# A change to a kernel

A Trainium2 kernel in raw Bass. Each change is traced through the code before it is run; then its result is given, and at the end why.

## The inputs

The reference program's inputs, by name, type and shape:

~~~text
L0_attn_x: float32 [4, 1024, 256]
L0_attn_Wq: float32 [256, 256]
L0_attn_bq: float32 [256]
L0_attn_Wk: float32 [256, 64]
L0_attn_bk: float32 [64]
L0_attn_Wv: float32 [256, 64]
L0_attn_bv: float32 [64]
L0_attn_Wc: float32 [64, 64]
L0_attn_We: float32 [64, 64]
L0_attn_Wo: float32 [256, 256]
L0_attn_bo: float32 [256]
L0_attn_gamma: float32 [256]
L0_attn_beta: float32 [256]
L0_ffn_W_r: float32 [256, 256]
L0_ffn_W_k: float32 [256, 256]
L0_ffn_W_v: float32 [256, 256]
L0_ffn_mu_r: float32 [256]
L0_ffn_mu_k: float32 [256]
~~~

## The kernel

This version passes the check below. Parts that the changes do not touch are left out, as marked.

~~~python
from contextlib import ExitStack
import numpy as np
import concourse.bass as bass
from concourse import mybir
P = 128
ALU = mybir.AluOpType
ACT = mybir.ActivationFunctionType
F32 = mybir.dt.float32
F32R = mybir.dt.float32r
AX_X = mybir.AxisListType.X
LN_EPS = 1e-5
DEN_EPS = 1e-6
def build(nc, x, wq, bq, wk, bk, wv, bv, wc, we, wo, bo, gamma, beta, w_r, w_k, w_v, mu_r, mu_k, out):
    NB, S, D = x.shape
    NC = S // P
    KD = D // P
    G, HD = 4, 16
    KV = G * HD
    HALF = P // 2
    T = NB * P
    XBUF, SLOTS = 3, 6
# ... lines 22 to 24 left out
    with ExitStack() as ctx:
        def sb(name, *shape):
            return ctx.enter_context(nc.sbuf_tensor(name, [P, *shape], F32))
        def pair(name, *shape):
            return [sb(f"{name}{i}", *shape) for i in range(2)]
        def sem(name):
            return ctx.enter_context(nc.semaphore(name))
        def bank(name, *shape):
            return ctx.enter_context(nc.psum_tensor(name, [P, *shape], F32))
        def flat(t):
            names = "abcd"[:len(t.shape) - 1]
            return t[:] if len(names) == 1 else t[:].rearrange(f"p {' '.join(names)} -> p ({' '.join(names)})")
# ... lines 37 to 41 left out
        ps_y = bank("ps_y", 512)
        x0, x1, x2 = bank("ps_x0", 512), bank("ps_x1", 512), bank("ps_x2", 512)
        z0, z1, z2, z3 = (ps_z[:, g, :] for g in range(G))
# ... lines 45 to 50 left out
        neg_one, neg_half, ln_eps = sb("neg_one", NB), sb("neg_half", NB), sb("ln_eps", NB)
        wait_carrier = sb("wait_carrier", 1)
        wc_in, we_in, bkv_col = sb("wc_in", 64), sb("we_in", 64), sb("bkv_col", 2)
        wcT, cewe = sb("wcT", 64), sb("cewe", KV)
# ... lines 55 to 58 left out
        wq_sb, wo_sb = sb("wq_sb", KD, 2, P), sb("wo_sb", 2, D)
# ... lines 60 to 62 left out
        x2_tok = [sb(f"x2_tok{i}", NB, D) for i in range(3)]
        stats0, mv0, rstd0, neg_mean0, nbias0 = sb("stats0", NB, 6), sb("mv0", NB, 2), sb("rstd0", NB), sb("neg_mean0", NB), sb("nbias0", NB)
        aT = sb("aT", KD, T)
        eq, qf = sb("eq", 2, T), pair("qf", 2, T)
        kb, ek, kf = sb("kb", NB, KV), sb("ek", NB, KV), sb("kf", NB, G, 2, HD)
        v_half, v_pad = sb("v_half", NB, 2, KV), pair("v_pad", NB, 2, G, 2, HD)
# ... lines 69 to 79 left out
        aT_p, wq_p = ([ctx.enter_context(nc.sbuf_tensor(f"{name}_{part}", [P, *shape], F32R)) for part in ("high", "low")]
# ... lines 81 to 83 left out
        s_aTh, s_aTl, wq_split = sem("aT_high"), sem("aT_low"), sem("wq_split")
# ... lines 85 to 89 left out
        stats2, mv2, rstd2, neg_mean2, nbias2 = sb("stats2", NB, 6), sb("mv2", NB, 2), sb("rstd2", NB), sb("neg_mean2", NB), sb("nbias2", NB)
        zT, dz = sb("zT", KD, NB, P + 1), sb("dz", KD, NB, P)
# ... lines 92 to 95 left out
        wkvT, bkv_lhs = view(k_act, 0, 2, D), view(k_act, 2 * D, 2, P)
# ... lines 97 to 99 left out
        wq_ready, out_stored, x_loaded = sem("wq_ready"), [sem(f"out_stored{i}") for i in range(2)], [sem(f"x_loaded{i}") for i in range(XBUF)]
        pool_link, pool_const, dve_const, bias_lhs = sem("pool_link"), sem("pool_const"), sem("dve_const"), sem("bias_lhs")
        prep_ps, prep_sb, ffn_w_ps, ffn_w_sb = sem("prep_ps"), sem("prep_sb"), sem("ffn_weights_ps"), sem("ffn_weights_ready")
        s_st0, s_rs0, s_nb0, s_a, s_xb, s_ab = (
            sem("stats0_done"), sem("rstd0_done"), sem("nbias0_ready"), sem("a_ready"), sem("xbeta_ready"), sem("abo_ready"))
        s_aT_ps, s_aT, s_q_ps, s_nq, s_eq, s_qf = (
            sem("aT_ps"), sem("aT_ready"), sem("q_ps"), sem("negq"), sem("expq"), sem("qf_ready"))
        s_kv_ps, s_kv, s_ek, s_ekm, s_kf, s_vh, s_vp = (
# ... lines 108 to 112 left out
        s_sc, s_pr, s_o, s_oT = sem("scores_ps"), sem("probs_ready"), sem("o_ps"), sem("oT_ready")
        s_y_ps, s_y, s_st1, s_rs1, s_t, s_x2 = (
            sem("y_ps"), sem("y_ready"), sem("stats1_done"), sem("rstd1_done"), sem("t_ready"), sem("x2_ready"))
        s_st2, s_rs2, s_nb2, s_z = sem("stats2_done"), sem("rstd2_done"), sem("nbias2_ready"), sem("z_ready")
        s_zT_ps, s_zcar, s_zT, s_dz, s_xk, s_xr = (
# ... lines 118 to 124 left out
        LAST = NC - 1
# ... lines 126 to 134 left out
        row_loads = [(dst[:], v.partition_broadcast(P)) for v, dst in ((bo, bo_bc), (beta, beta_bc), (gamma, gamma_bc))]
        row_loads += [(wo_sb[32 * g:32 * g + 32, :, :], wo[64 * g:64 * g + 64, :].rearrange("(a m) n -> m a n", a=2))
                      for g in range(G)]
# ... lines 138 to 144 stand in the diff
            def load(n):
                if n >= XBUF:
                    sp.wait_ge(s_xb, n - XBUF + 1)
# ... lines 148 to 179 left out
        def _(pool):
            PL = nc.gpsimd
# ... lines 182 to 186 left out
            def rstd(dst, mv, done, value):
                PL.tensor_tensor(dst[:], mv[:, :, 1], ln_eps[:], ALU.add).then_inc(done, 1)
                pool.wait_ge(done, value)
                PL.tensor_tensor(dst[:], dst[:], neg_half[:], ALU.pow).then_inc(done, 1)
            def scale_and_bias(n, mv, neg_mean, dst, nbias, stats_done, done, bias_done):
                pool.wait_ge(stats_done, 8 * n + 8)
                PL.tensor_tensor(neg_mean[:], mv[:, :, 0], neg_one[:], ALU.mult).then_inc(bias_done, 1)
# ... lines 194 to 206 left out
            def scale_residual(m):
                for b in range(NB + 1):
                    if b < NB:
                        pool.wait_ge(s_n1, b + 1)
                        PL.tensor_tensor(y_tok[:, b, :], y_tok[:, b, :], gamma_bc[:], ALU.mult).then_inc(s_t, 1)
                    if b:
                        pool.wait_ge(s_t, b)
                        PL.tensor_tensor(x2_tok[m % 3][:, b - 1, :], y_tok[:, b - 1, :], xb_tok[m % 2][:, b - 1, :],
                                         ALU.add).then_inc(s_x2, 1)
            def second_norm(m):
                if m >= 1:
                    pool.wait_ge(s_z, 4 * m)
                scale_and_bias(m, mv2, neg_mean2, rstd2, nbias2, s_st2, s_rs2, s_nb2)
            def add_bo(n):
# ... lines 221 to 223 left out
                PL.tensor_tensor(abo_tok[n % 2][:], a_tok[n % 2][:], bo_bc[:].unsqueeze(1).to_broadcast([P, NB, D]),
                                 ALU.add).then_inc(s_ab, 1)
            def add_beta(n):
                if n >= 2:
                    pool.wait_ge(s_x2, 4 * n - 4)
                pool.wait_ge(x_loaded[n % XBUF], x_value(n))
                PL.tensor_tensor(xb_tok[n % 2][:], x_in[n % XBUF][:], beta_bc[:].unsqueeze(1).to_broadcast([P, NB, D]),
                                 ALU.add).then_inc(s_xb, 1)
            def denominator_terms(n):
# ... lines 233 to 236 left out
                PL.tensor_tensor(prod[:], qf[n % 2][:], flat(ksum[n % 2]).unsqueeze(1).to_broadcast([P, 2, T]),
                                 ALU.mult).then_inc(s_prod, 1)
            def token_difference(m):
                for k in range(KD):
                    pool.wait_ge(s_zT, 2 * m + k + 1)
                    if m >= 1:
                        pool.wait_ge(s_xr, 2 * m - 1 + k)
                    PL.tensor_tensor(dz[:, k], zT[:, k, :, 1:P + 1], zT[:, k, :, 0:P], ALU.subtract).then_inc(s_dz, 1)
            def finish(m):
                for i in range(2):
# ... lines 247 to 249 left out
                    PL.tensor_tensor(out_tok[:, 2 * i:2 * i + 2, :], tanh_r[:, i].rearrange("p (b d) -> p b d", b=2),
                                     x2_tok[m % 3][:, 2 * i:2 * i + 2, :], ALU.add).then_inc(s_out, 1)
            def step(c):
                n, m, f = c + 1, c - 1, c - 2
                if f >= 0:
# ... lines 255 to 262 stand in the diff
                    add_beta(n)
                    denominator_terms(n)
                    second_norm(m)
                else:
# ... lines 267 to 269 left out
                    else:
                        pool.wait_ge(s_kf, 2 * n + 2)
# ... lines 272 to 285 stand in the diff
                if f >= 0:
                    finish(f)
            def finale(c):
                m, f = c - 1, c - 2
                token_difference(f)
                first_norm(m)
# ... lines 292 to 298 stand in the diff
                    pool.wait_ge(s_gl, 2 * i + 1)
                    pool.wait_ge(out_stored[i], 16 * c)
                    PL.tensor_tensor(out_tok[:, 2 * i, :], tanh_r[:, i, 0:D], x2_tok[c % 3][:, 2 * i, :],
                                     ALU.add).then_inc(s_lastp, 1)
            link(PL.memset(ident[:], 0.0))
            link(PL.affine_select(out=ident[:], in_=ident[:], compare_op=ALU.not_equal, fill=1.0, base=0,
# ... lines 305 to 312 left out
            PL.memset(neg_half[:], -0.5).then_inc(pool_const, 1)
            pool.wait_ge(pool_const, 1)
            for h in range(2):
                rows = slice(2 * h, 2 * h + 2)
                pool.wait_ge(s_var, h + 1)
                PL.tensor_tensor(rstd0[:, rows], rstd0[:, rows], neg_half[:, rows], ALU.pow).then_inc(s_rs0, 1)
            PL.tensor_tensor(neg_mean0[:], mv0[:, :, 0], neg_one[:], ALU.mult).then_inc(s_nb0, 1)
            pool.wait_ge(s_rs0, 2)
            pool.wait_ge(s_nb0, 1)
            PL.tensor_tensor(nbias0[:], neg_mean0[:], rstd0[:], ALU.mult).then_inc(s_nb0, 1)
# ... lines 323 to 329 left out
            for b in range(NB):
                rows = head_rows[32 * b:32 * b + 32, :, :].rearrange("p a (n d) -> p a n d", d=HD)
                last = PL.affine_select(out=rows, in_=rows, compare_op=ALU.not_equal, fill=1.0, base=0,
                                        pattern=[[-8, 2], [-1, 8], [0, HD]], channel_multiplier=1)
                if b < NB - 1:
                    link(last)
            last.then_inc(pool_const, 1)
# ... lines 337 to 342 stand in the diff
            add_beta(0)
            for c in range(LAST):
                step(c)
            finale(LAST)
        @block.tensor
        def _(pe):
            mm, tr = nc.tensor.matmul, nc.tensor.transpose
# ... lines 350 to 357 left out
            def keys_values(n):
                pe.wait_ge(s_aT, 2 * n + 2)
                for b in range(NB):
                    for k in range(KD):
                        last = mm(x0[:, b * P:(b + 1) * P], aT[:, k, b * P:(b + 1) * P], wkv_sb[:, k, :],
                                  start=(k == 0), stop=(k == KD - 1))
                last.then_inc(s_kv_ps, 1)
            def queries(n, a, bk_):
                for k in range(KD):
# ... lines 367 to 377 stand in the diff
            def keys_transposed(n):
                pe.wait_ge(s_kf, 2 * n + 2)
                if n >= 1:
                    pe.wait_ge(s_kd, n)
                for b in range(NB):
                    last = tr(x2[:, b * P:(b + 1) * P], kf[:, b, :, :, :], ident[:])
                last.then_inc(s_kT_ps, 1)
# ... lines 385 to 400 left out
            def spread_reciprocals(n, banks):
                pe.wait_ge(s_rden, n + 1)
                for a in range(2):
                    for b in range(NB):
                        rows = slice(32 * b, 32 * b + 32)
                        last = mm(banks[b][:, a * P:(a + 1) * P], head_rows[rows, a, :], rden[rows, :],
                                  start=True, stop=True, skip_group_check=True)
                last.then_inc(s_rb_ps, 1)
            def scores(c, b):
                if b == 0:
                    pe.wait_ge(s_kT, 2 * c + 2)
                    pe.wait_ge(s_qf, 2 * c + 2)
                    if c:
                        pe.wait_ge(s_pr, 8 * c)
                elif b == 1:
                    pe.wait_ge(s_rb, c + 1)
                else:
                    pe.wait_ge(s_pr, 8 * c + 2 * b)
                for u in range(2):
                    for g in range(G):
                        rows, t0 = slice(32 * g, 32 * g + 32), b * P + HALF * u
# ... lines 422 to 425 left out
            def outputs(c, b):
# ... lines 427 to 432 left out
                for u in range(2):
                    slot, t0 = (2 * c + u) % SLOTS, b * P + HALF * u
                    for g in range(G):
                        rows = slice(32 * g, 32 * g + 32)
# ... lines 437 to 451 left out
            def transpose_z(m, bk0, bk1):
                for b in range(NB):
                    pe.wait_ge(s_z, 4 * m + b + 1)
                    for k, bk_ in ((0, bk0), (1, bk1)):
                        last = tr(bk_[:, b * P:(b + 1) * P], z_tok[:, b, k * P:(k + 1) * P], ident[:])
                        if b == NB - 1:
                            last.then_inc(s_zT_ps, 1)
# ... lines 459 to 482 left out
            def mix_v(m, i, bk_):
                pe.wait_ge(s_ka, 2 * m + 2)
                for b in (2 * i, 2 * i + 1):
                    for k in range(KD):
                        last = mm(bk_[:, (b % 2) * D:(b % 2 + 1) * D], k_act[:, k, b * P:(b + 1) * P], wvT[:, k, :],
                                  start=(k == 0), stop=(k == KD - 1))
                last.then_inc(s_v_ps, 1)
            def mix_v_parts(m, i, bk_):
                pe.wait_ge(s_kah, ka_value(m))
                for b in (2 * i, 2 * i + 1):
                    out = bk_[:, (b % 2) * D:(b % 2 + 1) * D]
                    for k in range(KD):
                        for part in range(2):
                            mm(out, ka_p[0][:, k, b * P:(b + 1) * P], wv_p[part][:, k, :], start=(k == 0 and part == 0), stop=False)
                    if b == 0:
                        pe.wait_ge(s_kal, ka_value(m))
                    for k in range(KD):
                        last = mm(out, ka_p[1][:, k, b * P:(b + 1) * P], wv_p[0][:, k, :], start=False, stop=(k == KD - 1))
                last.then_inc(s_v_ps, 1)
# ... lines 502 to 521 left out
            def step(c):
# ... lines 523 to 531 left out
                if f >= 0:
                    pe.wait_ge(s_pr, 8 * c + 2)
                    spread_reciprocals(c, (z0, z1, z2, z3))
                    transpose_a(n, 1, (s_zT, 2 * f + 1))
                    pe.wait_ge(s_zT, 2 * f + 2)
                    out_projection(m, 0, x1)
                else:
# ... lines 539 to 546 left out
                    pe.wait_ge(s_pr, 8 * c + 2)
                    spread_reciprocals(c, (z0, z1, z2, z3))
                if m >= 0:
                    pe.wait_ge(s_aT, 2 * n + 1)
# ... lines 551 to 553 left out
                else:
                    keys_values(n)
                    scores(c, 1)
                middle_of_step(c, n, m, f)
            def first_full_step(c, n, m):
                transpose_a(n, 0, (s_kT, 2 * c + 2))
                transpose_a(n, 1, (s_den, c + 1))
# ... lines 561 to 570 stand in the diff
            def middle_of_step(c, n, m, f):
                if f >= 0:
                    pe.wait_ge(s_y, 2 * m + (1 if f else 2))
                    mix_r(f, 0, x1)
                    pe.wait_ge(s_y, 2 * m + 2)
                    mix_r(f, 1, x2)
# ... lines 577 to 597 stand in the diff
                elif m >= 0:
                    pe.wait_ge(s_y, 2 * m + 2)
                keys_transposed(n)
# ... lines 601 to 631 left out
            def finale(c):
# ... lines 633 to 635 left out
                pe.wait_ge(s_pr, 8 * c + 2)
# ... lines 637 to 647 left out
                pe.wait_ge(s_zT, 2 * f + 2)
# ... lines 649 to 654 left out
                pe.wait_ge(s_zT, 2 * f + 2)
# ... lines 656 to 663 left out
                mix_k(m, 0, z0)
                pe.wait_ge(s_rl, 2 * f + 2)
                mix_k(m, 1, z1)
                pe.wait_ge(s_th, 2 * f + 1)
                mix_r(m, 0, z2)
# ... lines 669 to 679 stand in the diff
                mix_k(c, 1, z1)
                pe.wait_ge(s_th, 2 * m + 1)
                pe.wait_ge(wr_split, 2)
                mix_r_parts(0, z2)
                pe.wait_ge(s_th, 2 * m + 2)
                mix_r_parts(1, z3)
# ... lines 686 to 699 left out
            pe.wait_ge(prep_sb, 1)
            mm(z0[0:64, 128:128 + KV], wcT[0:64, :], we_in[0:64, :], start=True, stop=True).then_inc(prep_ps, 1)
            keep_busy(3)
            for b in range(NB):
                pe.wait_ge(s_a, b + 1)
                for k, bk_ in ((0, x2), (1, x0)):
# ... lines 706 to 716 stand in the diff
                          start=True, stop=True)
            last.then_inc(prep_ps, 1)
            keep_busy(3)
            pe.wait_ge(prep_sb, 3)
            keys_values(0)
            pe.wait_ge(wq_ready, 1)
# ... lines 723 to 725 left out
            pe.wait_ge(s_kv, 2)
# ... lines 727 to 737 left out
        def _(act):
            AC = nc.scalar
            def copy(dst, src, **kw):
                return AC.activation(dst, src, ACT.Copy, **kw)
            def a_out(n, k):
# ... lines 743 to 745 left out
                copy(aT[:, k, :], (x2, x0)[k][:, :]).then_inc(s_aT, 1)
            def keys(n):
                act.wait_ge(s_kv, 2 * n + 1)
                if n >= 1:
                    act.wait_ge(s_kf, 2 * n)
                AC.activation(ek[:], kb[:], ACT.Exp).then_inc(s_ek, 1)
                act.wait_ge(s_kv, 2 * n + 2)
                copy(v_half[0:HALF, :, 0, :], v_half[0:HALF, :, 1, :]).then_inc(s_vh, 1)
            def queries(n, a, bk_):
                act.wait_ge(s_q_ps, 2 * n + a + 1)
                if n >= 1:
                    act.wait_ge(s_qf, 2 * n - 1 + a)
                AC.activation(eq[:, a, :], bk_[:, :], ACT.Relu, bias=neg_bq[:, a:a + 1], scale=-1.0).then_inc(s_nq, 1)
                act.wait_ge(s_nq, 2 * n + a + 1)
                AC.activation(eq[:, a, :], eq[:, a, :], ACT.Exp, scale=-1.0).then_inc(s_eq, 1)
            def values(n):
                act.wait_ge(s_kv, 2 * n + 2)
# ... lines 763 to 769 left out
            def double_keys(n):
                act.wait_ge(s_kf, 2 * n + 2)
                copy(kf[:, :, :, 1, :], kf[:, :, :, 0, :]).then_inc(s_kd, 1)
            def state_blocks(n):
                act.wait_ge(s_tail, n + 1)
                for u in range(2):
                    for j in range(2):
                        copy(state[:, (2 * n + 1 + u) % SLOTS, :, j, :], tail[n % 2][:, :, u, :],
                             scale=row_mask[:, j:j + 1]).then_inc(s_state, 1)
            def keys_transposed(n):
                act.wait_ge(s_ks, 4 * n + 4)
                if n >= 2:
                    act.wait_ge(s_sc, 8 * n - 8)
                for j in range(2):
                    copy(kfT[n % 2][:, :, j, :], x2[:, :].rearrange("p (r s) -> p r s", s=HALF),
                         scale=row_mask[:, j:j + 1]).then_inc(s_kT, 1)
            def reciprocals(n):
                act.wait_ge(s_rb_ps, n + 1)
# ... lines 788 to 800 stand in the diff
                act.wait_ge(s_nb1, 2 * m + 2)
                for b in range(NB):
                    AC.activation(y_tok[:, b, :], y_tok[:, b, :], ACT.Identity, bias=nbias1[:, b:b + 1],
                                  scale=rstd1[:, b:b + 1]).then_inc(s_n1, 1)
            def normalise_z(m):
                act.wait_ge(s_nb2, 2 * m + 2)
# ... lines 807 to 812 stand in the diff
                if m >= 1:
                    act.wait_ge(s_xr, 2 * m)
                copy(zT[:, :, :, 0], zT[:, :, :, P]).then_inc(s_zcar, 1)
                act.wait_ge(s_zcar, m + 1)
                for k, bk_ in ((0, bk0), (1, bk1)):
                    act.wait_ge(s_zT_ps, 2 * m + k + 1)
                    copy(zT[:, k, :, 1:P + 1], bk_[:, :].rearrange("p (b t) -> p b t", b=NB)).then_inc(s_zT, 1)
            def channel_k(m, n, bk_, parts=False):
                act.wait_ge(s_k_ps, 2 * m + n + 1)
                if m >= 1:
                    act.wait_ge(s_v_ps, 2 * m)
                AC.activation(k_act[:, n, :], bk_[:, :], ACT.Relu).then_inc(s_rl, 1)
                act.wait_ge(s_rl, 2 * m + n + 1)
                AC.activation(k_act[:, n, :], k_act[:, n, :], ACT.Square).then_inc(s_ka, 1)
                if parts:
                    act.wait_ge(s_ka, 2 * m + n + 1)
                    copy(ka_p[0][:, n, :], k_act[:, n, :]).then_inc(s_kah, 1)
# ... lines 830 to 834 left out
            def step(c):
# ... lines 836 to 839 left out
                if f >= 1:
                    reciprocals(c)
                a_out(n, 1)
                if f == 0:
                    normalise_z(0)
                    shift_z(0, x0, x2)
# ... lines 846 to 867 stand in the diff
                    gate_r(f, 1, x2)
# ... lines 869 to 882 stand in the diff
                    act.wait_ge(ffn_w_sb, 3)
                    copy(flat(wv_p[0]), flat(wvT)).then_inc(wv_split, 1)
                if m >= 1:
                    normalise_z(m)
            def finale(c):
                m, f = c - 1, c - 2
                reciprocals(c)
                shift_z(f, x1, x2)
                channel_k(f, 0, z0)
                channel_k(f, 1, z1)
                normalise_z(m)
# ... lines 894 to 901 stand in the diff
                gate_r(m, 1, z3)
                for k in range(KD):
                    act.wait_ge(s_xr, 2 * c + k + 1)
                    copy(xr_p[0][:, k, :], xr[:, k].rearrange("p b t -> p (b t)")).then_inc(s_xrh, 1)
                channel_k(c, 0, z0, True)
                channel_k(c, 1, z1, True)
# ... lines 908 to 916 left out
            copy(wkvT[0:64, :, :].rearrange("p i n -> p (i n)"), z1[0:64, :]).then_inc(prep_sb, 1)
            act.wait_ge(prep_ps, 2)
            copy(cewe[0:64, :], z0[0:64, 128:128 + KV]).then_inc(prep_sb, 1)
            act.wait_ge(q_in, Q_IN)
            for k in range(KD):
                last = copy(wq_sb[:, k, :, :].rearrange("p a (g m) -> p a g m", g=G),
                            wq_in[:, k, :].rearrange("p (g a m) -> p a g m", g=G, a=2))
            last.then_inc(wq_ready, 1)
            a_out(0, 0)
            a_out(0, 1)
# ... lines 927 to 934 stand in the diff
            act.wait_ge(s_ks, 4)
            for j in range(2):
                copy(kfT[0][:, :, j, :], x2[:, :].rearrange("p (r s) -> p r s", s=HALF),
                     scale=row_mask[:, j:j + 1]).then_inc(s_kT, 1)
            values(0)
            state_blocks(0)
            act.wait_ge(pool_const, 3)
            for c in range(LAST):
                step(c)
            finale(LAST)
        @block.vector
        def _(dve):
            V = nc.vector
# ... lines 948 to 957 stand in the diff
                if n >= 1:
# ... lines 959 to 973 stand in the diff
                dve.wait_ge(s_ekm, n + 1)
                for j in range(1 if n else 2):
                    V.scalar_tensor_tensor(out=kf[:, :, :, j, :], in0=kb[:].rearrange("p b (g d) -> p b g d", d=HD),
                                           scalar=1.0, in1=ek[:].rearrange("p b (g d) -> p b g d", d=HD),
                                           op0=ALU.add, op1=ALU.max).then_inc(s_kf, 2 if n else 1)
            def queries(n, a, bk_):
                dve.wait_ge(s_eq, 2 * n + a + 1)
                V.scalar_tensor_tensor(out=qf[n % 2][:, a, :], in0=bk_[:, :], scalar=bq_1[:, a:a + 1],
                                       in1=eq[:, a, :], op0=ALU.add, op1=ALU.max).then_inc(s_qf, 1)
            def key_sums(n):
# ... lines 984 to 986 left out
                for b in range(NB):
                    before = ksum[(n - 1) % 2][:, b, P - 1:P] if n else 0.0
                    V.tensor_tensor_scan(ksum[n % 2][:, b, :], ones[:], x2[:, b * P:(b + 1) * P], before,
                                         ALU.mult, ALU.add).then_inc(s_ks, 1)
            def states(n):
                dve.wait_ge(s_dS_ps, n + 1)
                V.tensor_tensor(tail[n % 2][:], x0[:, 0:NB * 2 * HD].rearrange("p (b u d) -> p b u d", b=NB, u=2),
                                tail[(n - 1) % 2][:, :, 1:2, :].to_broadcast([P, NB, 2, HD]), ALU.add).then_inc(s_tail, 1)
            def reciprocal(n):
# ... lines 996 to 998 left out
                V.tensor_scalar(rden[:], x0[:, 0:P], DEN_EPS, None, ALU.add).then_inc(s_den, 1)
                dve.wait_ge(s_den, n + 1)
                V.reciprocal(rden[:], rden[:]).then_inc(s_rden, 1)
            def prepare_denominators():
                dve.wait_ge(s_ks, 4)
                dve.wait_ge(s_qf, 2)
                V.tensor_tensor(prod[:], qf[0][:], flat(ksum[0]).unsqueeze(1).to_broadcast([P, 2, T]),
                                ALU.mult).then_inc(s_prod, 1)
            def mask(c, b):
# ... lines 1008 to 1010 left out
                V.tensor_tensor(probs[b % 2][:].rearrange("p g (r s) -> p g r s", s=HALF),
                                ps_z[:, :, 0:2 * P].rearrange("p g (r s) -> p g r s", s=HALF),
                                causal[:].unsqueeze(1).unsqueeze(1).to_broadcast([P, G, 4, HALF]),
                                ALU.mult).then_inc(s_pr, 2)
            def divide(c, b):
# ... lines 1016 to 1021 left out
                V.tensor_tensor(oT[c % 2][:, :, b, :].rearrange("p a (u s) -> p a u s", u=2),
                                ps_y[:, off:off + 2 * P].rearrange("p (u a s) -> p a u s", u=2, a=2),
                                rden_bc[c % 2][:, b, :, :].rearrange("p a (u s) -> p a u s", u=2), ALU.mult).then_inc(s_oT, 1)
            def add_residual(m, i, bk_):
                if i == 0:
                    dve.wait_ge(s_ab, m + 1)
                    if m >= 1:
                        dve.wait_ge(s_x2, 4 * m)
                        dve.wait_ge(s_rs1, 2 * m)
                dve.wait_ge(s_y_ps, 2 * m + i + 1)
                V.tensor_tensor(y_tok[:, 2 * i:2 * i + 2, :], bk_[:, :].rearrange("p (b d) -> p b d", b=2),
                                abo_tok[m % 2][:, 2 * i:2 * i + 2, :], ALU.add).then_inc(s_y, 1)
                dve.wait_ge(s_y, 2 * m + i + 1)
                row_stats(y_tok, stats1, s_st1, 8 * m, (2 * i, 2 * i + 1))
                if i == 1:
                    row_means(stats1, mv1, s_st1, 8 * m)
            def centre(m):
                dve.wait_ge(s_st1, 8 * m + 8)
# ... lines 1040 to 1052 stand in the diff
            def second_stats(m, rows=range(NB)):
                if m >= 1:
                    dve.wait_ge(s_nb2, 2 * m)
                dve.wait_ge(s_x2, 4 * m + rows[-1] + 1)
                row_stats(x2_tok[m % 3], stats2, s_st2, 8 * m, rows)
                if rows[-1] == NB - 1:
                    row_means(stats2, mv2, s_st2, 8 * m)
            def token_shift(m, k, dst, mu, done, read):
                if m >= 1:
                    dve.wait_ge(read, 2 * m)
# ... lines 1063 to 1072 stand in the diff
                dve.wait_ge(s_v_ps, 2 * m + i + 1)
                V.scalar_tensor_tensor(out=tanh_r[:, i, :], in0=tanh_r[:, i, :], scalar=1.0, in1=bk_[:, :],
                                       op0=ALU.add, op1=ALU.mult).then_inc(s_gt, 1)
            def step(c):
# ... lines 1077 to 1082 left out
                    norm_x(n + 1)
                if f < 0:
                    short_step(c, n, m)
# ... lines 1086 to 1094 stand in the diff
                mask(c, 1)
                keys_values(n)
                centre(m)
                key_features(n)
                low_a(n)
                second_residual(m)
# ... lines 1101 to 1112 left out
                low_part(f, 0)
                low_part(f, 1)
                reciprocal(n)
                divide(c, 3)
                gate(f, 0, x1)
# ... lines 1118 to 1124 stand in the diff
                if m >= 1:
                    dve.wait_ge(s_v_ps, 2 * m)
                V.tensor_tensor(ka_p[1][:, n, :], k_act[:, n, :], ka_p[0][:, n, :].bitcast(F32), ALU.subtract).then_inc(s_kal, 1)
            def short_step(c, n, m):
                if m >= 0:
                    low_a(n)
                    add_residual(m, 0, x1)
                    add_residual(m, 1, x2)
# ... lines 1133 to 1140 stand in the diff
                queries(n, 0, x0)
                if m >= 0:
                    second_stats(m, (0, 1))
                queries(n, 1, x1)
# ... lines 1145 to 1154 left out
            def finale(c):
# ... lines 1156 to 1171 left out
                add_residual(c, 0, x2)
                add_residual(c, 1, x0)
                token_shift(f, 0, *for_r)
                token_shift(f, 1, *for_r)
                centre(c)
                token_shift(m, 0, *for_k)
# ... lines 1178 to 1190 stand in the diff
                    dve.wait_ge(s_xrh, k + 1)
                    V.tensor_tensor(xr_p[1][:, k, :], xr[:, k].rearrange("p b t -> p (b t)"), xr_p[0][:, k, :].bitcast(F32),
                                    ALU.subtract).then_inc(s_xrl, 1)
                gate(m, 0, x1)
                gate(m, 1, ps_y)
                low_part(c, 0)
                low_part(c, 1)
                for b in range(NB):
# ... lines 1199 to 1201 left out
                    V.scalar_tensor_tensor(out=tanh_r[:, i, cols], in0=tanh_r[:, i, cols], scalar=1.0,
                                           in1=(x1, ps_y, x0, x2)[b][:, 0:D], op0=ALU.add, op1=ALU.mult).then_inc(s_gl, 1)
                    if b % 2:
                        dve.wait_ge(out_stored[i], 16 * c)
                        dve.wait_ge(s_gl, b + 1)
                        V.tensor_tensor(out_tok[:, b, :], tanh_r[:, i, cols], x2_tok[c % 3][:, b, :], ALU.add).then_inc(s_last, 1)
            for t in (*v_pad, v_half, tail[1]):
                V.memset(t[:], 0.0)
            V.memset(state[:, 0, :, :, :], 0.0).then_inc(s_state, 1)
            V.memset(ones[:], 1.0).then_inc(dve_const, 1)
            dve.wait_ge(x_loaded[0], x_value(0))
            for h in range(2):
                rows = slice(2 * h, 2 * h + 2)
                row_stats(x_in[0], stats0, s_st0, 0, (2 * h, 2 * h + 1))
                dve.wait_ge(s_st0, 4 * h + 2)
                V.memset(wait_carrier[:], 0.0)
                for b in (2 * h, 2 * h + 1):
                    V.bn_aggr(mv0[:, b, :], stats0[:, b, :]).then_inc(s_st0, 1)
                dve.wait_ge(s_st0, 4 * h + 4)
                V.tensor_scalar(rstd0[:, rows], mv0[:, rows, 1], LN_EPS, None, ALU.add).then_inc(s_var, 1)
# ... lines 1222 to 1229 left out
            def norm_x_scale(n):
                dve.wait_ge(s_st0, 8 * n + 8)
                for b in range(NB):
                    dve.wait_ge(s_rs0, 2 * n + (2 if n else b // 2 + 1))
                    V.tensor_scalar(a_tok[n % 2][:, b, :], x_in[n][:, b, :], mv0[:, b, 0:1], rstd0[:, b:b + 1], ALU.subtract,
                                    ALU.mult).then_inc(s_a, 1)
            norm_x_scale(0)
            norm_x(1)
# ... lines 1238 to 1244 stand in the diff
            queries(0, 0, x1)
            key_sums(0)
            queries(0, 1, z0)
# ... lines 1248 to 1272 left out
~~~

## The check

Each version is built for the chip and then run in the instruction-level simulator with its race detector on. The run must end, and the outputs must be finite and agree with the reference within bounds. A version can fail by a data race, a semaphore race, a deadlock, NaN or inf, wrong values, a read of memory that it has not written, or a refusal by the build. The simulator fills memory that was never written with NaN and refuses most reads of bytes that still belong to an earlier tile.

## Change 1, to the kernel above

~~~diff
--- before.py
+++ after.py
@@ -138,7 +138,7 @@
         row_loads += [(dst[:], v.rearrange("(k p) -> p k", p=P)) for v, dst in ((mu_r, mu_r_col), (mu_k, mu_k_col))]
         KV_IN, C_IN, BIAS_IN, Q_IN, FFN_IN, ROWS_IN = (
             16 * len(part) for part in (kv_loads, c_loads, bias_loads, q_loads, ffn_loads, row_loads))
-        ka_value = lambda m: 2 * m + 2 if m < LAST else 2 * (LAST - 2) + 2
+        ka_value = lambda m: 2 * m + 2 if m < LAST - 1 else 2 * m
         x_value = lambda n: 16 * (n // XBUF) + 16
         @block.sync
         def _(sp):
@@ -255,8 +255,6 @@
                     token_difference(f)
                 if n + 1 < NC:
                     norm_x(n + 1)
-                if f == 0:
-                    add_beta(n - 1)
                 if f >= 0:
                     add_bo(n)
                     first_norm(m)
@@ -272,14 +270,13 @@
                     if m < 0:
                         add_bo(n)
                         add_beta(n)
-                        pool.wait_ge(wq_split, 1)
-                        PL.tensor_tensor(wq_p[1][:], wq_sb[:], wq_p[0][:].bitcast(F32), ALU.subtract).then_inc(wq_split, 1)
                         pool.wait_ge(wr_split, 1)
                         PL.tensor_tensor(wr_p[1][:], wrT[:], wr_p[0][:].bitcast(F32), ALU.subtract).then_inc(wr_split, 1)
                     denominator_terms(n)
                     if m >= 0:
                         second_norm(m)
                         add_bo(n)
+                        add_beta(n)
                     else:
                         pool.wait_ge(wv_split, 1)
                         PL.tensor_tensor(wv_p[1][:], wvT[:], wv_p[0][:].bitcast(F32), ALU.subtract).then_inc(wv_split, 1)
@@ -292,7 +289,18 @@
                 second_norm(m)
                 first_norm(c)
                 token_difference(m)
-                second_norm(c)
+                for h in range(2):
+                    rows = slice(2 * h, 2 * h + 2)
+                    pool.wait_ge(s_st2, 8 * c + 4 * h + 4)
+                    if h == 0:
+                        pool.wait_ge(s_z, 4 * c)
+                    PL.tensor_tensor(neg_mean2[:, rows], mv2[:, rows, 0], neg_one[:, rows], ALU.mult).then_inc(s_nb2, 1)
+                    PL.tensor_tensor(rstd2[:, rows], mv2[:, rows, 1], ln_eps[:, rows], ALU.add).then_inc(s_rs2, 1)
+                    pool.wait_ge(s_rs2, 2 * c + 2 * h + 1)
+                    PL.tensor_tensor(rstd2[:, rows], rstd2[:, rows], neg_half[:, rows], ALU.pow).then_inc(s_rs2, 1)
+                    pool.wait_ge(s_rs2, 2 * c + 2 * h + 2)
+                    pool.wait_ge(s_nb2, 2 * c + 2 * h + 1)
+                    PL.tensor_tensor(nbias2[:, rows], neg_mean2[:, rows], rstd2[:, rows], ALU.mult).then_inc(s_nb2, 1)
                 finish(f)
                 finish(m)
                 for i in range(2):
@@ -337,6 +345,8 @@
             pool.wait_ge(pool_const, 2)
             PL.memset(zT[:], 0.0).then_inc(pool_const, 1)
             pool.wait_ge(pool_const, 3)
+            pool.wait_ge(wq_split, 1)
+            PL.tensor_tensor(wq_p[1][:], wq_sb[:], wq_p[0][:].bitcast(F32), ALU.subtract).then_inc(wq_split, 1)
             pool.wait_ge(rows_in, ROWS_IN)
             pool.wait_ge(s_prod, 1)
             add_bo(0)
@@ -367,11 +377,11 @@
                     last = mm(bk_[:, :], wq_sb[:, k, a, :], aT[:, k, :], start=(k == 0), stop=(k == KD - 1))
                 last.then_inc(s_q_ps, 1)
             def query_parts(n, a, bk_):
-                pe.wait_ge(s_aTh, 2 * n - 2)
+                pe.wait_ge(s_aTh, 2 * n)
                 for k in range(KD):
                     for part in range(2):
                         mm(bk_[:, :], wq_p[part][:, k, a, :], aT_p[0][:, k, :], start=(k == 0 and part == 0), stop=False)
-                pe.wait_ge(s_aTl, 2 * n - 2)
+                pe.wait_ge(s_aTl, 2 * n)
                 for k in range(KD):
                     last = mm(bk_[:, :], wq_p[0][:, k, a, :], aT_p[1][:, k, :], start=False, stop=(k == KD - 1))
                 last.then_inc(s_q_ps, 1)
@@ -561,10 +571,10 @@
                 out_projection(m, 0, x1)
                 pe.wait_ge(s_aT, 2 * n + 2)
                 transpose_z(0, x0, x2)
+                pe.wait_ge(s_pr, 8 * c + 2)
+                spread_reciprocals(c, (z0, z1, z2, z3))
                 pe.wait_ge(s_y, 2 * m + 1)
                 out_projection(m, 1, x1)
-                pe.wait_ge(s_pr, 8 * c + 2)
-                spread_reciprocals(c, (z0, z1, z2, z3))
                 scores(c, 1)
                 pe.wait_ge(s_zT, 2)
                 keys_values(n)
@@ -577,21 +587,15 @@
                 outputs(c, 0)
                 scores(c, 2)
                 pe.wait_ge(s_kv, 2 * n + 2)
-                if m >= 0:
-                    pe.wait_ge(wq_split, 2)
-                    query_parts(n, 0, x0)
-                else:
-                    queries(n, 0, x0)
+                pe.wait_ge(wq_split, 2)
+                query_parts(n, 0, x0)
                 if f >= 0:
                     pe.wait_ge(s_th, 2 * f + 1)
                 elif m >= 0:
                     pe.wait_ge(s_y, 2 * m + 1)
                 else:
                     pe.wait_ge(ffn_w_sb, 1)
-                if m >= 0:
-                    query_parts(n, 1, x1)
-                else:
-                    queries(n, 1, x1)
+                query_parts(n, 1, x1)
                 outputs(c, 1)
                 if f >= 0:
                     pe.wait_ge(s_th, 2 * f + 2)
@@ -669,11 +673,11 @@
                 pe.wait_ge(s_th, 2 * f + 2)
                 mix_r(m, 1, z3)
                 pe.wait_ge(s_zT, 2 * m + 2)
+                transpose_z(c, x0, x2)
                 pe.wait_ge(s_gt, 2 * f + 1)
-                mix_v(m, 0, x1)
-                transpose_z(c, x0, x2)
+                mix_v_parts(m, 0, x1)
                 pe.wait_ge(s_gt, 2 * f + 2)
-                mix_v(m, 1, ps_y)
+                mix_v_parts(m, 1, ps_y)
                 pe.wait_ge(s_rl, 2 * m + 1)
                 mix_k(c, 0, z0)
                 pe.wait_ge(s_rl, 2 * m + 2)
@@ -706,11 +710,11 @@
                     last = tr(bk_[:, b * P:(b + 1) * P], a_tok[0][:, b, k * P:(k + 1) * P], ident[:])
                     if b == NB - 1:
                         last.then_inc(s_aT_ps, 1)
-                if b == 0:
-                    pe.wait_ge(prep_sb, 2)
-                i, k = b // KD, b % KD
-                mm(ps_y[:, (k * 2 + i) * KV:(k * 2 + i + 1) * KV], wkvT[0:64, i, k * P:(k + 1) * P],
-                   cewe[0:64, :], start=True, stop=True)
+            pe.wait_ge(prep_sb, 2)
+            for i in range(2):
+                for k in range(KD):
+                    mm(ps_y[:, (k * 2 + i) * KV:(k * 2 + i + 1) * KV], wkvT[0:64, i, k * P:(k + 1) * P],
+                       cewe[0:64, :], start=True, stop=True)
             pe.wait_ge(bias_lhs, 1)
             for i in range(2):
                 last = mm(ps_y[:, 256 + i * KV:256 + (i + 1) * KV], bkv_lhs[0:64, i, :], cewe[0:64, :],
@@ -788,13 +792,13 @@
                 if n >= 2:
                     act.wait_ge(s_oT, 4 * n - 4)
                 copy(rden_bc[n % 2][:].rearrange("p b a t -> p b (a t)"), ps_z[:, :, 0:2 * P]).then_inc(s_rb, 1)
-            def normalise_x(n):
+            def normalise_x(n, rows=range(NB)):
                 act.wait_ge(x_loaded[n % XBUF], x_value(n))
                 act.wait_ge(s_nb0, 2 * n + 2)
                 if n >= 2:
                     act.wait_ge(s_aT_ps, 2 * n - 2)
                     act.wait_ge(s_ab, n - 1)
-                for b in range(NB):
+                for b in rows:
                     AC.activation(a_tok[n % 2][:, b, :], x_in[n % XBUF][:, b, :], ACT.Identity, bias=nbias0[:, b:b + 1],
                                   scale=rstd0[:, b:b + 1]).then_inc(s_a, 1)
             def normalise_y(m):
@@ -807,6 +811,8 @@
                 if m >= 1:
                     act.wait_ge(s_zT_ps, 2 * m)
                 for b in range(NB):
+                    if m == LAST and b == 2:
+                        act.wait_ge(s_nb2, 2 * m + 4)
                     AC.activation(z_tok[:, b, :], x2_tok[m % 3][:, b, :], ACT.Identity, bias=nbias2[:, b:b + 1],
                                   scale=rstd2[:, b:b + 1]).then_inc(s_z, 1)
             def shift_z(m, bk0, bk1):
@@ -846,22 +852,25 @@
                 if c == 0:
                     act.wait_ge(ffn_w_ps, 1)
                     copy(flat(wrT), x1[:, :]).then_inc(ffn_w_sb, 1)
-                if c >= 1:
-                    for k in range(KD):
-                        act.wait_ge(s_aT, 2 * n + k + 1)
-                        copy(aT_p[0][:, k, :], aT[:, k, :]).then_inc(s_aTh, 1)
-                if c <= 2:
+                if c in (0, 2):
                     reciprocals(c)
+                for k in range(KD):
+                    act.wait_ge(s_aT, 2 * n + k + 1)
+                    copy(aT_p[0][:, k, :], aT[:, k, :]).then_inc(s_aTh, 1)
+                if c == 1:
+                    reciprocals(c)
+                if c == 0:
+                    keys(n)
                 if n + 1 < NC:
                     normalise_x(n + 1)
-                keys(n)
+                if c >= 1:
+                    keys(n)
                 if f >= 0:
                     gate_r(f, 0, x1)
                 if c == 1:
                     normalise_y(m)
                 double_keys(n)
                 if c == 0:
-                    copy(flat(wq_p[0]), flat(wq_sb)).then_inc(wq_split, 1)
                     act.wait_ge(ffn_w_sb, 1)
                     copy(flat(wr_p[0]), flat(wrT)).then_inc(wr_split, 1)
                 if f >= 0:
@@ -869,14 +878,16 @@
                 queries(n, 0, x0)
                 queries(n, 1, x1)
                 values(n)
-                state_blocks(n)
                 if c == 0:
                     act.wait_ge(ffn_w_ps, 2)
                     copy(flat(wkT), x1[:, :]).then_inc(ffn_w_sb, 1)
+                    keys_transposed(n)
+                state_blocks(n)
                 if f >= 0:
                     channel_k(f, 0, x1, True)
                     channel_k(f, 1, x0, True)
-                keys_transposed(n)
+                if c >= 1:
+                    keys_transposed(n)
                 if c == 0:
                     act.wait_ge(ffn_w_ps, 3)
                     copy(flat(wvT), x1[:, :], scale=0.5).then_inc(ffn_w_sb, 1)
@@ -894,8 +905,8 @@
                 shift_z(m, x0, x2)
                 gate_r(f, 0, z2)
                 gate_r(f, 1, z3)
-                channel_k(m, 0, z0)
-                channel_k(m, 1, z1)
+                channel_k(m, 0, z0, True)
+                channel_k(m, 1, z1, True)
                 normalise_z(c)
                 shift_z(c, x0, x2)
                 gate_r(m, 0, z2)
@@ -927,8 +938,12 @@
             act.wait_ge(prep_ps, 3)
             copy(flat(wkv_sb), ps_y[:, 0:256])
             copy(bkv_bc[:], ps_y[:, 256:384]).then_inc(prep_sb, 1)
+            act.wait_ge(wq_ready, 1)
+            copy(flat(wq_p[0]), flat(wq_sb)).then_inc(wq_split, 1)
+            normalise_x(1, (0, 1))
             act.wait_ge(dve_const, 2)
             keys(0)
+            normalise_x(1, (2, 3))
             queries(0, 0, x1)
             queries(0, 1, z0)
             act.wait_ge(s_kT_ps, 1)
@@ -948,10 +963,10 @@
             def row_stats(src, stats, done, value, rows):
                 for b in rows:
                     V.bn_stats(stats[:, b, :], src[:, b, :]).then_inc(done, 1)
-            def row_means(stats, mv, done, value):
-                dve.wait_ge(done, value + NB)
+            def row_means(stats, mv, done, value, rows=range(NB)):
+                dve.wait_ge(done, value + len(rows))
                 V.memset(wait_carrier[:], 0.0)
-                for b in range(NB):
+                for b in rows:
                     V.bn_aggr(mv[:, b, :], stats[:, b, :]).then_inc(done, 1)
             def norm_x(n):
                 dve.wait_ge(x_loaded[n % XBUF], x_value(n))
@@ -959,15 +974,17 @@
                     dve.wait_ge(s_nb0, 2 * n)
                 row_stats(x_in[n % XBUF], stats0, s_st0, 8 * n, range(NB))
                 row_means(stats0, mv0, s_st0, 8 * n)
-            def keys_values(n):
+            def keys_values(n, parts=(0, 1)):
                 dve.wait_ge(s_kv_ps, n + 1)
                 if n >= 1:
                     dve.wait_ge(s_vp, 4 * n)
                     dve.wait_ge(s_dS_ps, n)
                 kv = x0[:, :].rearrange("p (b n) -> p b n", b=NB)
                 bias = bkv_bc[:].unsqueeze(1).to_broadcast([P, NB, 2 * KV])
-                V.tensor_tensor(kb[:], kv[:, :, 0:KV], bias[:, :, 0:KV], ALU.add).then_inc(s_kv, 1)
-                V.tensor_tensor(v_half[:, :, 1, :], kv[:, :, KV:2 * KV], bias[:, :, KV:2 * KV], ALU.add).then_inc(s_kv, 1)
+                if 0 in parts:
+                    V.tensor_tensor(kb[:], kv[:, :, 0:KV], bias[:, :, 0:KV], ALU.add).then_inc(s_kv, 1)
+                if 1 in parts:
+                    V.tensor_tensor(v_half[:, :, 1, :], kv[:, :, KV:2 * KV], bias[:, :, KV:2 * KV], ALU.add).then_inc(s_kv, 1)
             def key_features(n):
                 dve.wait_ge(s_ek, n + 1)
                 V.tensor_scalar(ek[:], ek[:], 1.0, None, ALU.min).then_inc(s_ekm, 1)
@@ -1040,13 +1057,13 @@
                 for b in range(NB):
                     V.scalar_tensor_tensor(out=y_tok[:, b, :], in0=y_tok[:, b, :], scalar=mv1[:, b, 0:1], in1=gamma_bc[:],
                                            op0=ALU.subtract, op1=ALU.mult).then_inc(s_t, 1)
-            def second_residual(m):
+            def second_residual(m, rows=range(NB)):
                 dve.wait_ge(s_rs1, 2 * m + 2)
                 dve.wait_ge(s_xb, m + 1)
                 if m >= 3:
                     dve.wait_ge(s_out, 2 * m - 4)
                     dve.wait_ge(s_z, 4 * m - 8)
-                for b in range(NB):
+                for b in rows:
                     dve.wait_ge(s_t, 4 * m + b + 1)
                     V.scalar_tensor_tensor(out=x2_tok[m % 3][:, b, :], in0=y_tok[:, b, :], scalar=rstd1[:, b:b + 1],
                                            in1=xb_tok[m % 2][:, b, :], op0=ALU.mult, op1=ALU.add).then_inc(s_x2, 1)
@@ -1063,10 +1080,9 @@
                 dve.wait_ge(s_dz, 2 * m + k + 1)
                 V.scalar_tensor_tensor(out=dst[:, k], in0=dz[:, k], scalar=mu[:, k:k + 1],
                                        in1=zT[:, k, :, 0:P], op0=ALU.mult, op1=ALU.add).then_inc(done, 1)
-            def token_difference(m):
-                for k in range(KD):
-                    dve.wait_ge(s_zT, 2 * m + k + 1)
-                    V.tensor_tensor(dz[:, k], zT[:, k, :, 1:P + 1], zT[:, k, :, 0:P], ALU.subtract).then_inc(s_dz, 1)
+            def token_difference(m, k):
+                dve.wait_ge(s_zT, 2 * m + k + 1)
+                V.tensor_tensor(dz[:, k], zT[:, k, :, 1:P + 1], zT[:, k, :, 0:P], ALU.subtract).then_inc(s_dz, 1)
             for_k, for_r = (xk, mu_k_col, s_xk, s_k_ps), (xr, mu_r_col, s_xr, s_r_ps)
             def gate(m, i, bk_):
                 dve.wait_ge(s_th, 2 * m + i + 1)
@@ -1086,9 +1102,10 @@
                     return
                 if f == 0:
                     add_residual(m, 0, x1)
-                    add_residual(m, 1, x1)
                 token_shift(f, 0, *for_r)
                 token_shift(f, 1, *for_r)
+                if f == 0:
+                    add_residual(m, 1, x1)
                 if f >= 1:
                     add_residual(m, 0, x1)
                     add_residual(m, 1, x2)
@@ -1118,7 +1135,7 @@
                 gate(f, 1, x2)
             def low_a(n):
                 for k in range(KD):
-                    dve.wait_ge(s_aTh, 2 * n - 3 + k)
+                    dve.wait_ge(s_aTh, 2 * n - 1 + k)
                     V.tensor_tensor(aT_p[1][:, k, :], aT[:, k, :], aT_p[0][:, k, :].bitcast(F32), ALU.subtract).then_inc(s_aTl, 1)
             def low_part(m, n):
                 dve.wait_ge(s_kah, ka_value(m) - 1 + n)
@@ -1133,8 +1150,10 @@
                     mask(c, 1)
                     keys_values(n)
                 else:
-                    keys_values(n)
+                    keys_values(n, (0,))
                     mask(c, 1)
+                    keys_values(n, (1,))
+                    low_a(n)
                 key_features(n)
                 divide(c, 0)
                 mask(c, 2)
@@ -1178,13 +1197,21 @@
                 token_shift(m, 1, *for_k)
                 token_shift(m, 0, *for_r)
                 token_shift(m, 1, *for_r)
-                second_residual(c)
-                second_stats(c)
+                for h in range(2):
+                    rows = (2 * h, 2 * h + 1)
+                    second_residual(c, rows)
+                    if h == 0:
+                        dve.wait_ge(s_nb2, 2 * c)
+                    dve.wait_ge(s_x2, 4 * c + 2 * h + 2)
+                    row_stats(x2_tok[c % 3], stats2, s_st2, 8 * c, rows)
+                    row_means(stats2, mv2, s_st2, 8 * c + 4 * h, rows)
+                low_part(m, 0)
+                low_part(m, 1)
                 gate(f, 0, x1)
                 gate(f, 1, ps_y)
-                token_difference(c)
-                token_shift(c, 0, *for_k)
-                token_shift(c, 1, *for_k)
+                for k in range(KD):
+                    token_difference(c, k)
+                    token_shift(c, k, *for_k)
                 token_shift(c, 0, *for_r)
                 token_shift(c, 1, *for_r)
                 for k in range(KD):
@@ -1238,7 +1265,6 @@
             dve.wait_ge(q_in, Q_IN)
             V.tensor_scalar(neg_bq[:], bq_col[:], -1.0, None, ALU.mult)
             V.tensor_scalar(bq_1[:], bq_col[:], 1.0, None, ALU.add).then_inc(dve_const, 1)
-            norm_x_scale(1)
             dve.wait_ge(prep_sb, 3)
             keys_values(0)
             key_features(0)
~~~

### Trace

1. The diff in order.
 - `ka_value` changes for m = LAST-1 and LAST.
 - Pool: `add_beta(2)` moves from step c=2 to c=1. The `wq_p[1]` subtract moves to the preamble. The last `second_norm(c)` becomes two row halves on `s_st2`, `s_rs2`, `s_nb2`.
 - PE: `query_parts` thresholds become 2n and it also runs at c=0. `spread_reciprocals` moves up in the first full step. In the finale, `transpose_z(c)` goes before `mix_v`, now `mix_v_parts(m)`. The key/value weight products in `ps_y` leave the transpose loop.
 - Act: `normalise_x` takes rows, and chunk 1 is normalised here in two halves. `aT_p[0]` is copied from c=0. Reciprocals, keys and `keys_transposed` are reordered. `channel_k(m)` uses parts in the finale. `normalise_z` gains a wait.
 - DVE: `row_means`, `keys_values` and `second_residual` take subsets. `token_difference` is per k. `low_a(1)` and `low_part(m)` are added, `norm_x_scale(1)` is removed, and one `add_residual` moves.

2. `ka_value`. Does the new formula match the `s_kah` increments? Steps run c=0..LAST-1, so f=0..LAST-3 gives 2(LAST-2). The finale's `channel_k(f, 0, z0)` has no parts. m=LAST-1 then brings 2LAST-2 = 2m, and c=LAST brings 2LAST = 2m. Both agree. `low_part(m, n)` waits `ka_value(m) - 1 + n`, that is 2m-1 and 2m. `s_kal` counts identically.

3. Reuse of `ka_p` and `k_act` in the finale. `channel_k(m)` waits `s_v_ps` 2m before writing `k_act`, and the copy to `ka_p[0]` follows, so the older readers are done. `low_part(m)` also waits `s_v_ps` 2m. Could `channel_k(c)` overwrite `k_act` while DVE reads it in `low_part(m)`? It waits `s_v_ps` 2c, which needs `mix_v_parts(m, 1)`, issued after `pe.wait_ge(s_kal, ka_value(m))`. Ordered.

4. Finale cycle, question: PE now blocks in `transpose_z(c)` before `mix_v_parts(m)`, and DVE blocks in `low_part(m)` before `gate(f)`. `transpose_z(c)` needs `s_z` from `normalise_z(c)`, which follows `channel_k(m)` on act. That needs `mix_k(m)`, earlier on PE, and `s_v_ps` 2m from chunk f. `normalise_z(c)` also needs pool's `s_nb2`, fed by DVE statistics issued before `low_part(m)`. `low_part(m)` needs only `s_kah` and `s_v_ps` 2m. `mix_v(f)` is in omitted lines, but the printed `s_gt, 2 * f + 1` wait guarding x1 puts it before this point. After `low_part`, DVE does `gate(f)`, and PE proceeds. No cycle.
 Banks: x0 and x2 were read by `shift_z(m)`, covered by `pe.wait_ge(s_zT, 2 * m + 2)`. x1 and `ps_y` keep their `s_gt` waits.

5. The split second norm. DVE half 0 adds two `bn_stats` (8c+2); `row_means` with value 8c waits 8c+2, then two aggregates give 8c+4. Half 1 goes to 8c+6, waits 8c+4+2, ends at 8c+8. Pool waits 8c+4 and 8c+8.
 `s_rs2` enters at 2c: half 0 gives 2c+1, 2c+2; half 1 gives 2c+3, 2c+4; the waits are 2c+2h+1 and 2c+2h+2. `s_nb2` runs the same way, and `nbias2` waits for 2c+1 or 2c+3.
 Act reads columns 0 and 1 after 2c+2 and columns 2 and 3 after `act.wait_ge(s_nb2, 2 * m + 4)`. Can half 1's `neg_mean2` increment stand in for half 0's `nbias2`? It is the next Pool instruction. The Trainium skill's GPSIMD page warns that one core may start the next instruction early, but an instruction completes only when all eight cores are done, and each core finishes its share of the earlier one first. The increments therefore keep order. Each core also reads only its own partitions here.
 Overwrites: `mv2` is guarded by `dve.wait_ge(s_nb2, 2 * c)`, `rstd2` and `nbias2` by `pool.wait_ge(s_z, 4 * c)`.

6. DVE `token_difference(c, k)`. `dz[:, 1]` is written after `token_shift(c, 0)`, which touches only k=0. The earlier chunk's readers of `dz` are DVE instructions; act's `shift_z(c)` waits `s_xr` 2c, which covers them, before it raises the `s_zT` that `token_difference(c, k)` waits for. `token_shift` waits `s_dz` 2c+k+1, reached by that k's own difference. Closed.

7. `wq` split. Act waits `wq_ready`, writes `wq_p[0]`, makes `wq_split` 1; pool subtracts and makes 2; PE waits 2. Pool now blocks before `add_bo(0)`. What act needs before the copy is `prep_ps` 3 and `s_aT_ps`; the printed pool work for `rstd0` lies earlier. The source of `bias_lhs` is not printed, but nothing after the pool wait in the printed preamble supplies it.

8. `normalise_x(1)` on act. Is `nbias0` for chunk 1 there? It waits `s_nb0` 4. Chunk 0 gives 2, and `normalise_x(2)` needs 6 while a `scale_and_bias` call gives 2, so chunk 1 yields its two. The call for chunk 1 is omitted. The removed `norm_x_scale(1)` needed `s_rs0` 4 ahead of DVE's `keys_values(0)`, while pool stops at `s_prod` afterwards, so that call precedes `s_prod`. The six hunk lines there hold no such call, so it also precedes the new `wq_split` wait.
 `s_a`: DVE's four increments precede act's, because act has passed `a_out(0, k)`, whose transposes waited for all four. `a_tok[1]` has no earlier reader. Pool's guard on overwriting `nbias0` is in omitted lines; `s_a` still advances by four per chunk.

9. `query_parts(1)` at c=0. Act writes `aT_p[0]` and brings `s_aTh` to 1 and 2; `low_a(1)` waits 1 and 2, `s_aTl` becomes 2, PE waits 2. For n=2 the DVE waits are 3 and 4, PE's is 4. Overwrite: act has waited `s_q_ps` 4 in `queries(1, 1, x1)` before starting chunk 2, so PE has finished with both halves of `aT_p`. DVE's read of `aT` was finished too, since the matmuls waited for `s_aTl`.

10. c=0 ordering. Act: `reciprocals(0)`, aT copies, `keys(1)`. DVE: `keys_values(1, (0,))`, `mask(0, 1)`, part 1, `low_a(1)`, `key_features(1)`. PE's `scores(0, 1)` needs `s_rb` 1, already issued by act. Act waits `s_kv` 3, exponentiates, then 4, which comes after the mask. `low_a(1)` needs act copies issued before `keys`. PE rewrites x0 only after `s_kv` 4, so the delayed part 1 read is safe. Then `wkT` is copied ahead of `keys_transposed(1)` and `state_blocks(1)`; these wait on DVE scans and states, which need the PE and DVE work shown and act's earlier `keys(1)` and `double_keys(1)`. Some of that DVE order (1145 to 1154) is omitted.

11. c=1 and c=2. `add_beta(2)` waits `s_x2` 4; `second_norm(0)` before it already needs chunk 0's statistics, hence those writes. At c=2 PE does `transpose_z(0)`, spread, `out_projection(1, 1, x1)`. Act does `shift_z(0)` then `reciprocals(2)`. DVE does `add_residual(1, 0)`, the shifts (fed by pool's `token_difference(0)` from `shift_z(0)`), then `add_residual(1, 1)`. Spread needs `mask(2, 0)`; its line is omitted, yet no printed line places it after `add_residual`. Reciprocals occur once per c: 0 and 2, 1, and f≥1.

12. PE preamble. The four `ps_y` products each use start and stop alone, after `prep_sb` 2, and act supplies that without needing these transposes. The `ps_y` columns and `prep_ps` 3 are unchanged.

13. Weighing: the counts, overwrites and cycles traced all close. The riskiest new access is `low_part(m)` with `mix_v_parts(m)` in the finale, closed by `pe.wait_ge(s_kal, ka_value(m))` with value 2m. What remains is omitted lines such as 686 to 699 and buffer views. The forecast is a pass.

Verdict before the run: it passes the check (chance of passing: 82 in 100).

### Result

The version passed the check. It also gave the right result on a Trainium2 chip.

## Why change 1 passed

A near version failed with a data race:

~~~text
RaceCondition: Single-core race (core 0)
READ(wq_sb) without proper synchronization with prior op WRITE(wq_sb) which is Activation instruction #11, but this READ is only synchronized with Activation instructions through #10.
Prior Instruction I-2820 : ACT Activation wait:S[q_weights_in]>=80 out=[dt.float32@wq_sb_set:[[512, 128], [1, 256]]] in=[dt.float32@xr_set+512:[[1024, 128], [32, 2], [64, 4], [1, 32]], 0, 1, 0] func=ActivationFunctionType.Copy 
Current Instruction I-2829 : ACT Activation out=[dt.float32r@wq_high_set:[[512, 128], [1, 512]]] in=[dt.float32@wq_sb_set:[[512, 128], [1, 512]], 0, 1, 0] func=ActivationFunctionType.Copy  update:S[wq_split]++1
~~~

From that version to this one:

~~~diff
--- before.py
+++ after.py
@@ -939,4 +939,5 @@
             copy(flat(wkv_sb), ps_y[:, 0:256])
             copy(bkv_bc[:], ps_y[:, 256:384]).then_inc(prep_sb, 1)
+            act.wait_ge(wq_ready, 1)
             copy(flat(wq_p[0]), flat(wq_sb)).then_inc(wq_split, 1)
             normalise_x(1, (0, 1))
~~~

The copy of `wq_sb` into `wq_p[0]` could most easily have broken. Two Activation copies in the `for k in range(KD)` loop write `wq_sb`, the second raising `wq_ready`. The copy into `wq_p[0]` reads all of it on the same engine, now in the preamble.

The rule comes from the message: issue order alone does not order an Activation read behind an earlier Activation write. The write is I-2820, the loop's first copy (256 of 512 elements per partition, waiting `q_weights_in` 80). The read is I-2829, synchronized only through instruction #10 while that write is #11. `act.wait_ge(wq_ready, 1)` is the only differing line. It waits on the loop's last copy, and the passing run shows the checker accepts this as covering the first.

In the earlier kernel the read stood in act's step at `c == 0`, after `queries(0, 0, x1)`. That waits `s_q_ps`, which PE raises; PE has `pe.wait_ge(wq_ready, 1)` after `keys_values(0)`. So the ordering likely came through PE; the PE calls between are left out.

The Trainium skill's VectorE page measures stale same-engine reads, including a ScalarE accumulator output used as the next `scale`; one intervening operation removed the DVE case. Here other Activation instructions intervene, so whether the near version would fail on a chip is open (not run).

The trace in hindsight. Step 7 decided the critical place: "Act waits `wq_ready`, writes `wq_p[0]`" names the protecting line. It treats it as a link in the `wq_split` chain and never asks whether the same-engine read needs it; step 13 ranks `low_part(m)` with `mix_v_parts(m)` as riskiest instead.



Steps 4, 7, 8, 10 and 11 leaned partly on left-out lines: `mix_v(f)`, the source of `bias_lhs`, the chunk 1 `scale_and_bias` call and the guard on `nbias0`, DVE order in the short step, the PE source of `s_dS_ps` (which step 10 calls shown), and the place of the `mask(2, 0)` call. The pass settles them for the simulated run; the chip result shows only that its run was right.

To carry over. When a copy moves earlier on the same Activation queue as the writes to its source, check that a wait that covers those writes, direct or through another engine, or an explicit drain still stands before the read.
